# A change to a kernel

A Trainium2 kernel in raw Bass. Each change is traced through the code before it is run; then its result is given, and at the end why.

## The inputs

From the reference program:

~~~python
kernel_name = 'mk_prb_d2_jaxref_r8_cd10b5'
~~~

The reference program's inputs, by name, type and shape:

~~~text
L0_attn_x: float32 [4, 512, 256]
L0_attn_w_qkv: float32 [768, 256]
L0_attn_w_proj: float32 [256, 256]
L0_attn_b_proj: float32 [256]
L0_ffn_gate_w: float32 [16, 256]
L0_ffn_w_gate: float32 [16, 176, 256]
L0_ffn_w_up: float32 [16, 176, 256]
L0_ffn_w_down: float32 [16, 256, 176]
L1_attn_W_in: float32 [512, 256]
L1_attn_b_in: float32 [512]
L1_attn_W_out: float32 [256, 512]
L1_attn_b_out: float32 [256]
L1_attn_gamma: float32 [512]
L1_attn_beta: float32 [512]
L1_ffn_gate_weight: float32 [8, 256]
L1_ffn_w_gate: float32 [8, 176, 256]
L1_ffn_w_up: float32 [8, 176, 256]
L1_ffn_w_down: float32 [8, 256, 176]
L1_ffn_sw_gate: float32 [352, 256]
L1_ffn_sw_up: float32 [352, 256]
L1_ffn_sw_down: float32 [256, 352]
~~~

## The kernel

This version passes the check below. Parts that the changes do not touch are left out, as marked.

~~~python
import concourse.bass as bass
from concourse import mybir
from contextlib import ExitStack
P = 128
BATCH, SEQ, DIM = 4, 512, 256
KD = DIM // P
BLOCKS = SEQ // P
TILES = BLOCKS * BATCH
COLS = BATCH * P
HEAD = 32
EPS_ATTN = 1e-15
EPS_NORM = 1e-5
EPS_TOPK = 1e-20
FE = 176
E0, K0 = 16, 6
E1, K1, SHARED = 8, 2, 2
CH0 = E0 * FE // P
CH1 = -(-(E1 + SHARED) * FE // P)
CHUNKS = (CH0, CH1)
UNITS0, UNITS1 = FE // CH0, FE // (CH1 - 1)
UNITS_LAST = FE - (CH1 - 1) * UNITS1
UNITS_SHARED = P - E1 * UNITS1
SHARED_LAST = SHARED * FE - (CH1 - 1) * UNITS_SHARED
assert UNITS0 * CH0 == FE and E1 * UNITS_LAST + SHARED_LAST <= min(P, E0 * UNITS_LAST) and E0 * UNITS1 >= P
HIDDEN = 512
KH = HIDDEN // P
LANES = KH * BATCH
W_SCALE = 64.0
H_SCALE = 64.0
Y_DESCALE = 1.0 / (W_SCALE * H_SCALE)
PIECE = 768
QKV, MISC, CHUNK0, REC = 0, 2, 3, 3 + CH0
SLOTS = REC + 3
EARLY = 8
WARM_UP = 26
STEPS = 10
HALF = STEPS // 2
TICKS = -(-SEQ // STEPS)
SLOTS_T = TICKS * STEPS
SPLIT_AT = (0, 32, 64)
def build(nc, x, weights, consts, vectors, out):
    f32, f16, bf16, i32 = mybir.dt.float32, mybir.dt.float16, mybir.dt.bfloat16, mybir.dt.int32
    ALU, ACT, AX = mybir.AluOpType, mybir.ActivationFunctionType, mybir.AxisListType
    DS = bass.ds
    ctx = ExitStack()
    with ctx:
        def sb(name, shape, dt=f32):
            return ctx.enter_context(nc.sbuf_tensor(name, shape, dt))
        def sem(name):
            return ctx.enter_context(nc.semaphore(name))
        W = sb("W", [P, SLOTS, 2, PIECE], f16)
# ... lines 52 to 54 left out
        US = sb("US", [P, LANES, SLOTS_T + 8])
# ... lines 56 to 63 left out
        BD = sb("BD", [P, BATCH, 2, P])
        KS = sb("KS", [P, BATCH, 2, P // HEAD])
        rden = sb("rden", [P, BATCH * DIM // HEAD])
        zeros = sb("zeros", [P, COLS], bf16)
        sel = sb("sel", [P, 3, P], bf16)
        CS = sb("CS", [P, 3, COLS])
# ... lines 70 to 88 left out
        def scratch(n, dt=f32):
            return scr[:, n:n + 2, :].rearrange("p a n -> p (a n)").bitcast(dt)
# ... lines 91 to 97 left out
        oT = scratch(4, f16).rearrange("p (h two n) -> p h two n", h=2, two=2)
# ... lines 99 to 103 left out
        def bank(name):
            return ctx.enter_context(nc.psum_tensor(name, [P, 512], f32))
        G = bank("G")
        U = [bank("U0"), bank("U1")]
        C = bank("C")
        Y = [[bank("Y00"), bank("Y01")], [bank("Y10"), bank("Y11")]]
        SUM = P + 1
        IN_G = 2 * BATCH - 6
# ... lines 112 to 129 left out
        shifted_done = sem("shifted_done")
# ... lines 131 to 133 left out
        cwT_done = sem("cwT_done")
# ... lines 135 to 137 left out
        kvsum_masked = sem("kvsum_masked")
        q_done = sem("q_done")
        q_copied = sem("q_copied")
# ... lines 141 to 150 left out
        spread_copied = sem("spread_copied")
# ... lines 152 to 156 left out
        down_done = sem("down_done")
# ... lines 158 to 169 left out
        PHASES = [(0, j) for j in range(BLOCKS)] + [(1, j) for j in range(BLOCKS)]
        PAIRS = (CH0 // 2, CH1 // 2)
        FIRST_TICK = 7
        def chunks_before(layer, j):
            return j * CH0 if layer == 0 else BLOCKS * CH0 + j * CH1
        def tick_of(layer, j, k):
            pairs = (j * PAIRS[0] if layer == 0 else BLOCKS * PAIRS[0] + j * PAIRS[1]) + k
            return pairs - PAIRS[0] - FIRST_TICK
        def has_tick(layer, j, k):
            return 0 <= tick_of(layer, j, k) < TICKS
        def loads(layer, j, k):
            late = PAIRS[0] - 1
            if (layer, j) == (0, 0) and k < (SLOTS - EARLY) // 2:
                return 2, EARLY, 0
            if (layer, j) == (0, BLOCKS - 1) and k >= 1:
                return 1, SLOTS, 1
            if (layer, j) == (1, 0) and k < CH1 - late:
                return 1, SLOTS + late, 0
            return None
        SUM_COPY, SUM_TURN, NORM, NORM_TURN, INPUT_A, INPUT_B = 1, 2, 2, 4, 5, 6
        LOGITS, ROUTE, CW_TURN = 5, 6, 9
        LATE_CW_TURN = 4
        QUERY, DENOM, NUMER = 8, 9, 10
        O_TURN, OPEN = 0, 1
        FIRST_DENOM, FIRST_NUMER, FIRST_O_TURN, FIRST_PROJECT = 1, 2, 3, 4
        EARLY_ROUTE = (2, 4, 6)
        SPREAD = (7, 5)
        SPREAD_LAST = 3
        STATES = 6
        def stages(phase):
            layer, j = PHASES[phase]
            own, other = Y[phase % 2], Y[(phase + 1) % 2]
            front = [[] for _ in range(PAIRS[layer])]
            woven = [[] for _ in range(PAIRS[layer])]
            if phase == 0:
                front[OPEN].append(("open", (own,)))
                front[FIRST_DENOM].append(("denom", (0, other)))
                front[FIRST_NUMER].append(("numer", (0, other)))
                front[FIRST_O_TURN].append(("o_turn", (0, other)))
                front[FIRST_PROJECT].append(("project", (0, own, False)))
                for i, k in enumerate(EARLY_ROUTE):
                    woven[k].append(("route", (i + 1, 0)))
                    front[k + 2].append(("cw_turn", (i + 1, other[0])))
            elif layer == 0:
                front[O_TURN].append(("o_turn", (j, own)))
                front[OPEN].append(("project", (j, own, True)))
            else:
                front[OPEN].append(("open", (own,)))
            if phase:
                front[SUM_COPY].append(("sum_copy", (phase - 1, other)))
                front[SUM_TURN].append(("sum_turn", (phase - 1, other)))
            if 1 <= phase <= BLOCKS:
                r = BLOCKS + phase - 1
                woven[NORM].append(("norm", (phase - 1, 0)))
                woven[NORM + 1].append(("norm", (phase - 1, STEPS)))
                front[NORM_TURN].append(("norm_turn", (r, other)))
                front[LOGITS].append(("logits", (r, other[1])))
                front[INPUT_A].append(("inputs", (phase - 1, 0, other)))
                front[INPUT_B].append(("inputs", (phase - 1, 2, other)))
                woven[ROUTE].append(("route", (r, 0)))
            if phase < BLOCKS - 1:
                front[QUERY].append(("query", (phase + 1, other)))
                front[DENOM].append(("denom", (phase + 1, other)))
            if 1 <= phase < BLOCKS:
                front[CW_TURN].append(("cw_turn", (BLOCKS + phase - 1, other[1])))
            elif phase == BLOCKS + 1:
                front[LATE_CW_TURN].append(("cw_turn", (2 * BLOCKS - 1, other[1])))
            if phase < BLOCKS - 1:
                front[NUMER].append(("numer", (phase + 1, other)))
            if layer == 1:
                front[SPREAD_LAST].append(("spread", (phase, True)))
                if phase + 1 < len(PHASES):
                    front[STATES].append(("states", (j, own)))
            if phase + 1 < len(PHASES):
                front[SPREAD[layer]].append(("spread", (phase + 1, False)))
            if phase == 1:
                front[FIRST_TICK].append(("first_tick", ()))
            elif 1 < phase < BLOCKS:
                front[FIRST_TICK].append(("more_inputs", (phase,)))
            elif phase == BLOCKS + 1:
                front[0].append(("more_inputs", (BLOCKS,)))
            return front, woven
        def run_phase(eng, phase, pair, share):
            layer, j = PHASES[phase]
            front, woven = ([[s for s in at if s[0] in share] for at in table] for table in stages(phase))
            pairs = range(PAIRS[layer])
            kinds = [(has_tick(layer, j, k), loads(layer, j, k)) for k in pairs]
            def cut(k):
                return (k in (0, 1) or front[k] or woven[k] or woven[k - 1] or kinds[k] != kinds[k - 1]
                        or tick_of(layer, j, k) == 1 or (kinds[k][1] and kinds[k][1][0] == 1))
            cuts = [k for k in pairs if cut(k)] + [PAIRS[layer]]
            for a, b in zip(cuts, cuts[1:]):
                for name, args in front[a]:
                    share[name](*args)
                ticks, load = kinds[a]
                def run(k, ticks=ticks, load=load, woven=woven[a]):
                    pieces = [load[0] * (k - load[2]) + load[1] + i for i in range(load[0])] if load else []
                    pair(k, tick_of(layer, j, k) if ticks else None, pieces, woven)
                if b - a == 1:
                    run(a)
                else:
                    with eng.Fori(a, b) as k:
                        run(k)
        def after(eng, semaphore, value):
            if not isinstance(value, int) or value > 0:
                eng.wait_ge(semaphore, value)
        def slot_of(piece):
            return piece - SLOTS + CHUNK0 if isinstance(piece, int) and piece >= SLOTS else piece
        def spreads(phase, last):
            return phase + 1 + max(0, phase - BLOCKS) + last
        def spread_slot(phase, last):
            return CS[:, 2 if last else phase % 2, :]
        def states_ready(t):
            return 2 * (t // STEPS) + (1 if t % STEPS < HALF else 2)
        def head_cols(b, h):
            return slice((b * 2 + h) * (P // HEAD), (b * 2 + h + 1) * (P // HEAD))
        block = ctx.enter_context(nc.Block())
        @block.sync
        def _(sp):
            def load_x(j):
                sp.dma_start(xres[:, j, :, :], x[:, P * j:P * j + P, :].rearrange("b t d -> t b d"))\
                  .then_inc(x_loaded[j], 16)
            def load_early(s):
                sp.dma_start(early[:, s * PIECE:(s + 1) * PIECE], weights[s, :, :]).then_inc(early_loaded[s], 16)
# ... lines 294 to 317 left out
        def _(pe):
            def weight(slot, part, off):
                return W[:, DS(slot, 1), part, off:off + P].rearrange("p o n -> p (o n)")
            PRODUCTS = ((0, 0), (0, 1), (1, 0))
            def split_product(bank_, terms, start=True, stop=True):
                n, count = 0, len(PRODUCTS) * len(terms)
                for w, act in terms:
                    for wp, ap in PRODUCTS:
                        last = nc.tensor.matmul(bank_, w(wp), act(ap), start=start and n == 0,
                                                stop=stop and n == count - 1)
                        n += 1
                return last
            def norm_turn(i, pair):
                for b in range(BATCH):
                    pe.wait_ge(xn_done, BATCH * i + b + 1)
                    for kd in range(KD):
                        last = nc.tensor.transpose(pair[kd][:, b * P:(b + 1) * P], xn[:, b, kd * P:(kd + 1) * P], ident)
                last.then_inc(xn_turned, 1)
            def logits(r, bank_):
                j, experts = r % BLOCKS, (E0, E1)[r // BLOCKS]
                off = 2 * DIM + (r // BLOCKS) * KD * E0
                pe.wait_ge(xtail_done, KD * (r + 1))
                for b in range(BATCH):
                    n = 0
                    for kd in range(KD):
                        for xp in range(2):
                            for wp in range(2):
                                last = nc.tensor.matmul(
                                    bank_[:, b * experts:(b + 1) * experts], xT[:, j, kd, xp, b * P:(b + 1) * P],
                                    W[:, MISC, wp, off + kd * experts:off + (kd + 1) * experts],
                                    start=n == 0, stop=n == 4 * KD - 1)
                                n += 1
                last.then_inc(logits_done, 1)
            def cw_turn(r, bank_):
                pe.wait_ge(cw_done, r + 1)
                if r < BLOCKS:
                    pe.wait_ge(shifted_done, BLOCKS)
                if 1 < r < BLOCKS:
                    pe.wait_ge(cwT_done, r)
                for b in range(BATCH):
                    last = nc.tensor.transpose(bank_[:, :].bitcast(bf16)[:, b * P:(b + 1) * P], cw3[:, b, :], identb[:, :])
                last.then_inc(cw_turned, 1)
            def query(j, pair):
                if j == 0:
                    pe.wait_ge(xtail_done, KD * BLOCKS)
                elif j == 1:
                    pe.wait_ge(cwT_done, BLOCKS)
                else:
                    pe.wait_ge(u_copied, KH * (j - 1))
                    pe.wait_ge(shifted_done, BLOCKS + j - 1)
                for h in range(2):
                    split_product(pair[h][:, :], [
                        (lambda p_, kd=kd: W[:, QKV + kd, p_, h * P:(h + 1) * P],
                         lambda p_, kd=kd: xT[:, j, kd, p_, :]) for kd in range(KD)]).then_inc(q_done, 1)
            def denom(j, pair):
                pe.wait_ge(q_copied, 2 * (j + 1))
                for b in range(BATCH):
                    for h in range(2):
                        last = nc.tensor.matmul(pair[0][:, head_cols(b, h)], qT[h][:, b * P:(b + 1) * P], KS[:, b, h, :],
                                                start=True, stop=True)
                last.then_inc(den_done, 1)
            def numer(j, pair):
                pe.wait_ge(rden_done, j + 1)
                if j >= 2:
                    pe.wait_ge(cwT_done, BLOCKS + j - 1)
                for b in range(BATCH):
                    for h in range(2):
                        at = (b % 2) * DIM + h * P
                        last = nc.tensor.matmul(pair[b // 2][:, at:at + P], qT[h][:, b * P:(b + 1) * P], BD[:, b, h, :],
                                                start=True, stop=True)
                    if b % 2:
                        last.then_inc(num_done, 1)
            def o_turn(j, pair):
                pe.wait_ge(o_done, 2 * (j + 1))
                for h in range(2):
                    for b in range(BATCH):
                        last = nc.tensor.transpose(pair[h][:, b * P:(b + 1) * P], otok[:, b, h * P:(h + 1) * P], ident)
                    last.then_inc(o_turned, 1)
            def project(j, pair, opens):
                pe.wait_ge(otail_done, 2 * (j + 1))
                for dh in range(KD):
                    split_product(pair[dh][:, :], [
                        (lambda p_, h=h: W[:, MISC, p_, h * DIM + dh * P:h * DIM + (dh + 1) * P],
                         lambda p_, h=h: oT[:, h, p_, :]) for h in range(2)], start=opens, stop=False)
            def open_sum(pair):
                pe.wait_ge(kvsum_masked, 2 * 2 * BATCH)
                for dh in range(KD):
                    nc.tensor.matmul(pair[dh][:, :], zeros[:, 0:P], zeros[:, :], start=True, stop=False)
            def states(j, pair):
                pe.wait_ge(states_out, states_ready(P * (j + 1)))
                for dh in range(KD):
                    def w_out(c, dh=dh):
                        slot, off = (REC + c, HIDDEN) if c < 2 else (REC + 2, (c - 2) * DIM)
                        return lambda p_: W[:, slot, p_, off + dh * P:off + (dh + 1) * P]
                    split_product(pair[dh][:, :], [
                        (w_out(c), lambda p_, c=c: US16[:, BATCH * c:BATCH * (c + 1), P * j + 1:P * j + P + 1, p_])
                        for c in range(KH)], start=False, stop=False)
            def sum_turn(phase, pair):
                pe.wait_ge(y_copied, KD * (phase + 1))
                for half in range(2):
                    for b in range(2):
                        for dh in range(KD):
                            at = b * DIM + dh * P
                            last = nc.tensor.transpose(pair[half][:, at:at + P],
                                                       yT[dh][:, (2 * half + b) * P:(2 * half + b + 1) * P], ident)
                    last.then_inc(y_turned, 1)
            def inputs(j, c0, pair):
                pe.wait_ge(xtail_done, KD * (BLOCKS + j + 1))
                if c0:
                    pe.wait_ge(u_copied, KH * j + c0)
                if j == 0:
                    pe.wait_ge(pieces_split, SLOTS)
                for c in range(c0, c0 + 2):
                    if c == 1:
                        pe.wait_ge(shifted_done, BLOCKS + j + 1)
                    split_product(pair[c - c0][:, :], [
                        (lambda p_, kd=kd: W[:, REC + kd, p_, c * P:(c + 1) * P],
                         lambda p_, kd=kd: xT[:, j, kd, p_, :]) for kd in range(KD)]).then_inc(u_done, 1)
            def spread(phase, last):
                pe.wait_ge(cwT_done, phase + 1)
                after(pe, spread_copied, spreads(phase, last) - 1)
                nc.tensor.matmul(C[:, :], sel[:, 2 if last else phase // BLOCKS, :],
                                 cwT[:, phase // BLOCKS, phase % BLOCKS, :], start=True, stop=True).then_inc(spread_done, 1)
            share = {"spread": spread, "o_turn": o_turn, "project": project, "open": open_sum, "cw_turn": cw_turn,
                     "sum_turn": sum_turn, "norm_turn": norm_turn, "inputs": inputs, "logits": logits,
                     "query": query, "denom": denom, "numer": numer, "states": states}
            def keys_values(j, b):
                t = BATCH * j + b
                after(pe, kv_copied, t - 1)
                pe.wait_ge(xhead_done, KD * (j + 1))
                n = 0
                for xp, wp in PRODUCTS:
                    if b == 0 and xp == 1:
                        pe.wait_ge(xtail_done, KD * (j + 1))
                    for kd in range(KD):
                        last = nc.tensor.matmul(U[b % 2][:, :], xT[:, j, kd, xp, b * P:(b + 1) * P],
                                                W[:, QKV + kd, wp, DIM:3 * DIM], start=n == 0, stop=n == KD * 3 - 1)
                        n += 1
                last.then_inc(kv_done, 1)
            def add_keys_values(j, b):
                pe.wait_ge(kv_copied, BATCH * j + b + 1)
                for h in range(2):
                    last = nc.tensor.matmul(kvsum[2 * b + h], kr[b % 2][:, h * P:(h + 1) * P], vx[b % 2][:, h, :],
                                            start=False, stop=j == BLOCKS - 1, skip_group_check=True)
                return last
# ... lines 463 to 470 left out
            before = None
            for j in range(BLOCKS):
                for b in range(BATCH):
                    if b == 1:
                        after(pe, shifted_done, j)
                        logits(j, C)
                    if b == 2 and j + 1 < BLOCKS:
                        norm_turn(j + 1, Y[1])
                    keys_values(j, b)
                    if before:
                        add_keys_values(*before)
                    before = (j, b)
            add_keys_values(*before).then_inc(kvsum_done, 1)
# ... lines 484 to 487 left out
            def gate_up(layer, j, c, a):
                n = chunks_before(layer, j) + c
                slot = CHUNK0 + c
                if (layer, j) == (0, 0):
                    pe.wait_ge(pieces_split, c + CHUNK0 + 1)
                if (layer, j) == (1, 0):
                    pe.wait_ge(pieces_split, c + SLOTS + 1)
                def product(bank_, off):
                    return split_product(bank_[:, :], [
                        (lambda p_, kd=kd: weight(slot, p_, off + kd * P),
                         lambda p_, kd=kd: xT[:, j, kd, p_, :]) for kd in range(KD)])
                if (layer, j) == (0, 0):
                    pe.wait_ge(kvsum_masked, 2 * IN_G)
                after(pe, silu_done, n)
                product(G, 0).then_inc(gate_done, 1)
                after(pe, gated_done, n - 1)
                product(U[a], KD * P).then_inc(up_done, 1)
            def down(phase, c, a, stop=False):
                layer, j = PHASES[phase]
                pe.wait_ge(htail_done, chunks_before(layer, j) + c + 1)
                act = (hh, hl)
                for dh in range(KD):
                    last = split_product(Y[phase % 2][dh][:, :], [
                        (lambda p_: weight(CHUNK0 + c, p_, 2 * KD * P + dh * P), lambda p_: act[p_][:, a, :])],
                        start=False, stop=stop)
                last.then_inc(down_done, 1)
            def last_down(phase, a):
                down(phase, CHUNKS[PHASES[phase][0]] - 2 + a, a, stop=a == 1)
            for phase, (layer, j) in enumerate(PHASES):
                def pair(k, tick, pieces, woven):
                    for a in range(2):
                        gate_up(layer, j, 2 * k + a, a)
                        if not isinstance(k, int) or k:
                            down(phase, 2 * k + a - 2, a)
                        elif phase:
                            last_down(phase - 1, a)
                run_phase(pe, phase, pair, share)
            last_down(len(PHASES) - 1, 0)
            states(BLOCKS - 1, Y[(len(PHASES) - 1) % 2])
            last_down(len(PHASES) - 1, 1)
            sum_turn(len(PHASES) - 1, Y[(len(PHASES) - 1) % 2])
        @block.scalar
        def _(act):
            def split_head(slot, src):
                nc.scalar.activation(W[:, DS(slot, 1), 0, :].rearrange("p o n -> p (o n)"), src, ACT.Copy,
                                     scale=W_SCALE).then_inc(heads_split, 1)
            def split_early(s):
                act.wait_ge(early_loaded[s], 16)
                split_head(s, early[:, s * PIECE:(s + 1) * PIECE])
            def split_staged(piece, a):
                act.wait_ge(stage_loaded[a], 8 * (piece - EARLY - a) + 16)
                if isinstance(piece, int) and piece >= SLOTS:
                    act.wait_ge(down_done, (BLOCKS - 1) * CH0 + piece - SLOTS + 1)
                split_head(slot_of(piece), stage[:, a, :])
            def norm_turn(i, pair):
                act.wait_ge(xn_turned, i + 1)
                for kd in range(KD):
                    nc.scalar.activation(xT[:, i % BLOCKS, kd, 0, :], pair[kd][:, :], ACT.Copy).then_inc(xhead_done, 1)
            def logits(r, bank_):
                act.wait_ge(shifted_done, r + 1)
                g = gexp[:, r % BLOCKS, :, 0:(E0, E1)[r // BLOCKS]]
                nc.scalar.activation(g, g, ACT.Exp, scale=1.0 / W_SCALE).then_inc(exp_done, 1)
            def cw_turn(r, bank_):
                act.wait_ge(cw_turned, r + 1)
                nc.scalar.activation(cwT[:, r // BLOCKS, r % BLOCKS, :], bank_[:, :].bitcast(bf16)[:, 0:COLS], ACT.Copy)\
                  .then_inc(cwT_done, 1)
            def query(j, pair):
                for h in range(2):
                    act.wait_ge(q_done, 2 * j + h + 1)
                    nc.scalar.activation(qT[h], pair[h][:, :], ACT.Relu, scale=1.0 / W_SCALE).then_inc(q_copied, 1)
            def o_turn(j, pair):
                for h in range(2):
                    act.wait_ge(o_turned, 2 * j + h + 1)
                    nc.scalar.activation(oT[:, h, 0, :], pair[h][:, :], ACT.Copy, scale=H_SCALE).then_inc(ohead_done, 1)
            def sum_copy(phase, pair):
                layer, j = PHASES[phase]
                act.wait_ge(down_done, chunks_before(layer, j) + CHUNKS[layer])
                for dh in range(KD):
                    bias = vec[:, 3 * KH + layer * KD + dh:3 * KH + layer * KD + dh + 1]
                    nc.scalar.activation(yT[dh], pair[dh][:, :], ACT.Identity, bias=bias, scale=Y_DESCALE)\
                      .then_inc(y_copied, 1)
            def inputs(j, c0, pair):
                for c in range(c0, c0 + 2):
                    act.wait_ge(u_done, KH * j + c + 1)
                    nc.scalar.activation(US[:, BATCH * c:BATCH * (c + 1), P * j:P * (j + 1)],
                                         pair[c - c0][:, :].rearrange("p (b t) -> p b t", b=BATCH), ACT.Identity,
                                         bias=ubias[:, c:c + 1], scale=1.0 / W_SCALE).then_inc(u_copied, 1)
            def first_tick():
                nc.scalar.activation(ring[:, 0, 0::2], gam[:, 0::2], ACT.Copy).then_inc(state_done, 1)
            def spread(phase, last):
                act.wait_ge(spread_done, spreads(phase, last))
                used = phase if last else phase - 1
                if used > 0:
                    act.wait_ge(h_done, chunks_before(*PHASES[used]))
                nc.scalar.activation(spread_slot(phase, last), C[:, :], ACT.Copy).then_inc(spread_copied, 1)
            share = {"spread": spread, "norm_turn": norm_turn, "logits": logits, "cw_turn": cw_turn, "query": query, "o_turn": o_turn,
                     "sum_copy": sum_copy, "inputs": inputs, "first_tick": first_tick}
            for s in reversed(range(CHUNK0)):
                split_early(s)
            norm_turn(0, Y[1])
            act.wait_ge(ones_made, 1)
            for j in range(BLOCKS):
                for b in range(BATCH):
                    if b == 2 and j + 1 < BLOCKS:
                        norm_turn(j + 1, Y[1])
                    act.wait_ge(kv_done, BATCH * j + b + 1)
                    nc.scalar.activation(kr[b % 2], U[b % 2][:, 0:DIM], ACT.Relu, scale=1.0 / W_SCALE)
                    nc.scalar.activation(vx[b % 2][:, :, 0:P], U[b % 2][:, DIM:2 * DIM].rearrange("p (h e) -> p h e", h=2),
                                         ACT.Copy, scale=1.0 / W_SCALE).then_inc(kv_copied, 1)
                if j:
# ... lines 598 to 605 left out
            def silu(n, a):
                act.wait_ge(gate_done, n + 1)
                after(act, gated_done, n - 1)
                nc.scalar.activation(sg[a], G[:, :], ACT.Silu, scale=1.0 / W_SCALE).then_inc(silu_done, 1)
            def h_head(n, a):
                act.wait_ge(h_done, n + 1)
                nc.scalar.activation(hh[:, a, :], h32[a], ACT.Copy).then_inc(hhead_done, 1)
            def step(tick, i):
                if tick is None:
                    return
                if i == HALF - 1:
                    after(act, states_out, 2 * tick)
                if i == STEPS - 1:
                    act.wait_ge(states_out, 2 * tick + 1)
                act.wait_ge(z_done, STEPS * tick + i + 1)
                nc.scalar.activation(ring[:, (i + 1) % STEPS, 0::2], zbuf[:, 1::2], ACT.Tanh).then_inc(state_done, 1)
            for phase, (layer, j) in enumerate(PHASES):
                def pair(k, tick, pieces, woven):
                    n = chunks_before(layer, j) + 2 * k
                    for a in range(2):
                        step(tick, HALF * a)
                        silu(n + a, a)
                        for i in range(1, HALF - 1):
                            step(tick, HALF * a + i)
                        if a or phase or not isinstance(k, int) or k:
                            h_head(n + a - 1, 1 - a)
                        step(tick, HALF * a + HALF - 1)
                    for a, piece in enumerate(pieces):
                        split_staged(piece, piece % 2 if len(pieces) == 1 else a)
                run_phase(act, phase, pair, share)
            n = chunks_before(*PHASES[-1]) + CHUNKS[1]
            act.wait_ge(down_done, n - 2)
            h_head(n - 1, 1)
            sum_copy(len(PHASES) - 1, Y[(len(PHASES) - 1) % 2])
        @block.vector
        def _(dve):
            ordered = [0]
            def mark(ins):
                ordered[0] += 1
                return ins.then_inc(dve_order, 1)
            def settle():
                dve.wait_ge(dve_order, ordered[0])
            def norm(j, part):
                if part in (0, 4, 5, 6, 7, 8, 9, 10, 11):
                    settle()
                if part < BATCH:
                    mark(nc.vector.bn_stats(stats[:, part, :], xres[:, j, part, :]))
                elif part == 4:
                    for b in range(BATCH):
                        mark(nc.vector.bn_aggr(mv[:, b, :], stats[:, b, :]))
                elif part == 5:
                    mark(nc.vector.tensor_scalar(var[:, :], mv[:, :, 1], EPS_NORM, None, ALU.add))
                elif part == 6:
                    mark(nc.vector.tensor_scalar(guess[:, :], var[:, :].bitcast(i32), 1, None, ALU.logical_shift_right))
                    mark(nc.vector.tensor_scalar(half_var[:, :], var[:, :], -0.5, None, ALU.mult))
                elif part == 7:
                    mark(nc.vector.tensor_scalar(rstd[:, :].bitcast(i32), guess[:, :], -1.0, float(0x5F3759DF),
                                                 ALU.mult, ALU.add))
                elif part < 11:
                    mark(nc.vector.tensor_tensor(var[:, :], rstd[:, :], rstd[:, :], ALU.mult))
                    settle()
                    mark(nc.vector.tensor_tensor(var[:, :], var[:, :], half_var[:, :], ALU.mult))
                    settle()
                    mark(nc.vector.scalar_tensor_tensor(out=rstd[:, :], in0=var[:, :], scalar=1.5, in1=rstd[:, :],
                                                        op0=ALU.add, op1=ALU.mult))
                elif part < 11 + BATCH:
                    b = part - 11
                    nc.vector.tensor_scalar(xn[:, b, :], xres[:, j, b, :], mv[:, b, 0:1], rstd[:, b:b + 1],
                                            ALU.subtract, ALU.mult).then_inc(xn_done, 1)
            def norm_turn(i, pair):
                for kd in range(KD):
                    dve.wait_ge(xhead_done, KD * i + kd + 1)
                    nc.vector.tensor_tensor(xT[:, i % BLOCKS, kd, 1, :], pair[kd][:, :], xT[:, i % BLOCKS, kd, 0, :],
                                            ALU.subtract).then_inc(xtail_done, 1)
            def split_tail(slot, count, src):
                dve.wait_ge(heads_split, count + 1)
                dst = W[:, DS(slot, 1), :, :].rearrange("p o h n -> p (o h) n")
                nc.vector.scalar_tensor_tensor(out=dst[:, 1, :], in0=src, scalar=W_SCALE, in1=dst[:, 0, :],
                                               op0=ALU.mult, op1=ALU.subtract).then_inc(pieces_split, 1)
            def logits(r, bank_):
                E = (E0, E1)[r // BLOCKS]
                lg = bank_[:, 0:BATCH * E].rearrange("p (b e) -> p b e", e=E)
                dve.wait_ge(logits_done, r + 1)
                settle()
                if r:
                    dve.wait_ge(shifted_done, r)
                mark(nc.vector.tensor_reduce(gmax[:, :], lg, AX.X, ALU.max))
                settle()
                nc.vector.tensor_tensor(gexp[:, r % BLOCKS, :, 0:E], lg, gmax[:, :].unsqueeze(2).broadcast_to([P, BATCH, E]),
                                        ALU.subtract).then_inc(shifted_done, 1)
            def route(r, part):
                layer = r // BLOCKS
                E, K = ((E0, K0), (E1, K1))[layer]
# ... lines 699 to 703 left out
                def split_part(n):
                    piece = cw3[:, :, SPLIT_AT[n]:SPLIT_AT[n] + E]
                    if n == 2:
                        nc.vector.tensor_copy(piece, cw).then_inc(cw_done, 1)
                        return
                    mark(nc.vector.tensor_copy(piece, cw))
                    settle()
                    mark(nc.vector.tensor_tensor(cw, cw, piece, ALU.subtract))
# ... lines 712 to 754 left out
            def denom(j, pair):
                dve.wait_ge(den_done, j + 1)
                settle()
                if j:
                    dve.wait_ge(o_done, 2 * j)
                mark(nc.vector.tensor_scalar(rden[:, :], pair[0][:, 0:BATCH * DIM // HEAD], EPS_ATTN, None, ALU.add))
                settle()
                nc.vector.reciprocal(rden[:, :], rden[:, :]).then_inc(rden_done, 1)
            def numer(j, pair):
                dve.wait_ge(rden_done, j + 1)
                heads = 2 * DIM // HEAD
                for half in range(2):
                    dve.wait_ge(num_done, 2 * j + half + 1)
                    nc.vector.tensor_tensor(
                        otok[:, 2 * half:2 * half + 2, :].rearrange("p b (h e) -> p (b h) e", e=HEAD),
                        pair[half][:, :].rearrange("p (h e) -> p h e", e=HEAD),
                        rden[:, half * heads:(half + 1) * heads].unsqueeze(2).broadcast_to([P, heads, HEAD]),
                        ALU.mult).then_inc(o_done, 1)
            def o_turn(j, pair):
                for h in range(2):
                    dve.wait_ge(ohead_done, 2 * j + h + 1)
                    nc.vector.scalar_tensor_tensor(out=oT[:, h, 1, :], in0=pair[h][:, :], scalar=H_SCALE, in1=oT[:, h, 0, :],
                                                   op0=ALU.mult, op1=ALU.subtract).then_inc(otail_done, 1)
            def sum_turn(phase, pair):
                j = PHASES[phase][1]
                for half in range(2):
                    dve.wait_ge(y_turned, 2 * phase + half + 1)
                    nc.vector.tensor_tensor(xres[:, j, 2 * half:2 * half + 2, :], xres[:, j, 2 * half:2 * half + 2, :],
                                            pair[half][:, :].rearrange("p (b d) -> p b d", b=2), ALU.add)\
                      .then_inc(x_added, 1)
                if phase < BLOCKS:
                    dve.wait_ge(x_added, 2 * (phase + 1))
            share = {"logits": logits, "route": route, "denom": denom, "numer": numer, "o_turn": o_turn,
                     "sum_turn": sum_turn, "norm": norm, "norm_turn": norm_turn}
            def block_stats(j):
                dve.wait_ge(x_loaded[j], 16)
                for part in range(BATCH):
                    norm(j, part)
            mark(nc.vector.memset(gam[:, :], 0.0))
            for n in range(2):
                mark(nc.vector.memset(vx[n][:, :, P:SUM], 1.0))
            block_stats(0)
            dve.wait_ge(consts_loaded, 32)
            for b in range(BATCH):
                mark(nc.vector.tensor_copy(gam[:, :].rearrange("p (c b two) -> p c b two", b=BATCH, two=2)[:, :, b, 1],
                                           vec[:, 0:KH]))
            mark(nc.vector.tensor_tensor(ubias[:, :], vec[:, KH:2 * KH], vec[:, 2 * KH:3 * KH], ALU.add))
            settle()
            nc.vector.tensor_copy(identb[:, :], ident).then_inc(ones_made, 1)
            for j in range(BLOCKS):
                for part in range(BATCH, 11 + BATCH):
                    if part == 11:
                        after(dve, xn_turned, j)
                    norm(j, part)
                if j == 0:
                    for s in reversed(range(MISC)):
                        split_tail(s, MISC - s, early[:, s * PIECE:(s + 1) * PIECE])
                    norm_turn(0, Y[1])
                    block_stats(1)
                else:
# ... lines 815 to 820 left out
            logits(BLOCKS - 1, C)
            dve.wait_ge(kvsum_done, 1)
            for g in reversed(range(2 * BATCH)):
                b, h, kv = g // 2, g % 2, kvsum[g]
                nc.vector.tensor_tensor(BD[:, b, h, :], mask, kv[:, 0:P], ALU.mult).then_inc(kvsum_masked, 1)
                nc.vector.tensor_tensor(KS[:, b, h, :], mask[:, ::HEAD], kv[:, P:SUM].broadcast_to([P, P // HEAD]),
                                        ALU.mult).then_inc(kvsum_masked, 1)
            dve.wait_ge(pieces_split, EARLY)
            mark(nc.vector.memset(US[:, :, SEQ:SLOTS_T + 8], 0.0))
            def step(tick, i):
                if tick is None:
                    return
                if i % HALF == 0:
                    dve.wait_ge(u_in_ring, 2 * tick + i // HALF + 1)
                dve.wait_ge(state_done, STEPS * tick + i + 1)
                nc.vector.tensor_tensor_scan(zbuf[:, :], gam[:, :], ring[:, i, :], 0.0, ALU.mult, ALU.add)\
                  .then_inc(z_done, 1)
            def gated(n, a):
                dve.wait_ge(silu_done, n + 1)
                dve.wait_ge(up_done, n + 1)
                after(dve, htail_done, n - 1)
                nc.vector.tensor_tensor(h32[a], sg[a], U[a][:, :], ALU.mult).then_inc(gated_done, 1)
            def routed(phase, last, n, a):
                dve.wait_ge(gated_done, n + 1)
                dve.wait_ge(spread_copied, spreads(phase, last))
                nc.vector.tensor_tensor(h32[a], h32[a], spread_slot(phase, last), ALU.mult).then_inc(h_done, 1)
            for phase, (layer, j) in enumerate(PHASES):
                def pair(k, tick, pieces, woven):
                    def step_and(i):
                        step(tick, i)
                        for name, (block_, first) in woven:
                            share[name](block_, first + i)
# ... lines 853 to 871 left out
            def split_tail(s, heads, n):
                scaled = early[:, s * PIECE:(s + 1) * PIECE]
                pool.wait_ge(heads_split, heads + 1)
                nc.gpsimd.tensor_scalar(scaled, scaled, W_SCALE, None, ALU.mult).then_inc(early_scaled, 1)
                pool.wait_ge(early_scaled, n + 1)
                if n == 1:
                    pool.wait_ge(pieces_split, CHUNK0)
                nc.gpsimd.tensor_tensor(W[:, s, 1, :], scaled, W[:, s, 0, :], ALU.subtract).then_inc(pieces_split, 1)
# ... lines 880 to 898 left out
            def h_tail(n, a):
                pool.wait_ge(hhead_done, n + 1)
                nc.gpsimd.tensor_tensor(hl[:, a, :], h32[a], hh[:, a, :], ALU.subtract).then_inc(htail_done, 1)
            def rows_of(half, which):
                return ring[:, half * HALF:(half + 1) * HALF, which::2].rearrange("p r l -> p l r")
            def take_u(tick, half):
                nc.gpsimd.tensor_copy(rows_of(half, 1), US[:, :, DS(STEPS * tick + half * HALF, HALF)]).then_inc(u_in_ring, 1)
            def keep_states(tick, half):
                span = US16[:, :, DS(STEPS * tick + half * HALF, HALF), :]
                kept = state_scaled[:, half, :, :]
                nc.gpsimd.tensor_tensor(kept, rows_of(half, 0), h_scale[:, :, :], ALU.mult).then_inc(state_scaled_done, 1)
                pool.wait_ge(state_scaled_done, 2 * tick + half + 1)
                nc.gpsimd.tensor_copy(span[:, :, :, 0], kept).then_inc(state_head, 1)
                pool.wait_ge(state_head, 2 * tick + half + 1)
                nc.gpsimd.tensor_tensor(span[:, :, :, 1], kept, span[:, :, :, 0], ALU.subtract)\
                  .then_inc(states_out, 1)
            def first_tick():
                pool.wait_ge(u_copied, KH)
                take_u(0, 0)
            def more_inputs(blocks):
                pool.wait_ge(u_copied, KH * blocks)
# ... lines 920 to 937 left out
def kernel(**inputs):
# ... lines 939 to 942 left out
    def over_rows(m):
        t = np.ascontiguousarray(m.T)
        return t.reshape(t.shape[0] // P, P, t.shape[1])
    def chunk_rows(parts, chunks, last):
        rows = np.full((chunks, P), -1)
        at, at_last = 0, 0
        for first, count, units in parts:
            full = chunks - last
            rows[:full, at:at + units] = first + np.arange(full * units).reshape(full, units)
            at += units
            rest = count - full * units
            if rest:
                rows[full, at_last:at_last + rest] = first + full * units + np.arange(rest)
                at_last += rest
        return rows
    def chunk_pieces(gates, ups, downs, rows):
        res = np.zeros((len(rows), P, PIECE), gates.dtype)
        for c, units in enumerate(rows):
            gate, up, down = (np.where(units[:, None] < 0, m.dtype.type(0), m[units]) for m in (gates, ups, downs))
            for i, m in enumerate((gate, up)):
                t = over_rows(m)
                for kd in range(KD):
                    res[c, :, (i * KD + kd) * P:(i * KD + kd + 1) * P] = t[kd]
            res[c, :, 2 * KD * P:] = down
        return res
    def rows_of_down(w):
        return np.swapaxes(w, 1, 2).reshape(-1, DIM)
# ... lines 970 to 976 left out
    last = np.zeros((P, PIECE), qkv.dtype)
# ... lines 978 to 987 left out
    def column(v):
        return v.reshape(-1, P).T
# ... lines 990 to 996 left out
    aps = [nc.dram_tensor(n, v.shape, f32, kind="ExternalInput").ap() for n, v in arrays.items()]
    out = nc.dram_tensor("out", x.shape, f32, kind="ExternalOutput").ap()
# ... lines 999 to 1002 left out
~~~

## The check

Each version is built for the chip and then run in the instruction-level simulator with its race detector on. The run must end, and the outputs must be finite and agree with the reference within bounds. A version can fail by a data race, a semaphore race, a deadlock, NaN or inf, wrong values, a read of memory that it has not written, or a refusal by the build. The simulator fills memory that was never written with NaN and refuses most reads of bytes that still belong to an earlier tile.

## Change 1, to the kernel above

~~~diff
--- before.py
+++ after.py
@@ -187,13 +187,13 @@
                 return 1, SLOTS + late, 0
             return None
         SUM_COPY, SUM_TURN, NORM, NORM_TURN, INPUT_A, INPUT_B = 1, 2, 2, 4, 5, 6
-        LOGITS, ROUTE, CW_TURN = 5, 6, 9
+        LOGITS, ROUTE, CW_TURN = 5, 6, 8
         LATE_CW_TURN = 4
-        QUERY, DENOM, NUMER = 8, 9, 10
-        O_TURN, OPEN = 0, 1
+        QUERY, DENOM, NUMER = 7, 8, 9
+        O_TURN, PROJECT = 0, 2
         FIRST_DENOM, FIRST_NUMER, FIRST_O_TURN, FIRST_PROJECT = 1, 2, 3, 4
         EARLY_ROUTE = (2, 4, 6)
-        SPREAD = (7, 5)
+        SPREAD = (9, 5)
         SPREAD_LAST = 3
         STATES = 6
         def stages(phase):
@@ -202,22 +202,20 @@
             front = [[] for _ in range(PAIRS[layer])]
             woven = [[] for _ in range(PAIRS[layer])]
             if phase == 0:
-                front[OPEN].append(("open", (own,)))
                 front[FIRST_DENOM].append(("denom", (0, other)))
                 front[FIRST_NUMER].append(("numer", (0, other)))
                 front[FIRST_O_TURN].append(("o_turn", (0, other)))
-                front[FIRST_PROJECT].append(("project", (0, own, False)))
+                front[FIRST_PROJECT].append(("project", (0, own)))
                 for i, k in enumerate(EARLY_ROUTE):
                     woven[k].append(("route", (i + 1, 0)))
-                    front[k + 2].append(("cw_turn", (i + 1, other[0])))
+                    front[k + 2].append(("cw_turn", (i + 1, C)))
             elif layer == 0:
                 front[O_TURN].append(("o_turn", (j, own)))
-                front[OPEN].append(("project", (j, own, True)))
-            else:
-                front[OPEN].append(("open", (own,)))
             if phase:
                 front[SUM_COPY].append(("sum_copy", (phase - 1, other)))
                 front[SUM_TURN].append(("sum_turn", (phase - 1, other)))
+            if 1 <= phase < BLOCKS:
+                front[PROJECT].append(("project", (j, own)))
             if 1 <= phase <= BLOCKS:
                 r = BLOCKS + phase - 1
                 woven[NORM].append(("norm", (phase - 1, 0)))
@@ -231,9 +229,9 @@
                 front[QUERY].append(("query", (phase + 1, other)))
                 front[DENOM].append(("denom", (phase + 1, other)))
             if 1 <= phase < BLOCKS:
-                front[CW_TURN].append(("cw_turn", (BLOCKS + phase - 1, other[1])))
+                front[CW_TURN].append(("cw_turn", (BLOCKS + phase - 1, C)))
             elif phase == BLOCKS + 1:
-                front[LATE_CW_TURN].append(("cw_turn", (2 * BLOCKS - 1, other[1])))
+                front[LATE_CW_TURN].append(("cw_turn", (2 * BLOCKS - 1, C)))
             if phase < BLOCKS - 1:
                 front[NUMER].append(("numer", (phase + 1, other)))
             if layer == 1:
@@ -277,6 +275,14 @@
             return piece - SLOTS + CHUNK0 if isinstance(piece, int) and piece >= SLOTS else piece
         def spreads(phase, last):
             return phase + 1 + max(0, phase - BLOCKS) + last
+        def turned_before(phase, last):
+            if phase > BLOCKS + 1:
+                return 2 * BLOCKS
+            return min(2 * BLOCKS - 1, BLOCKS + phase - 1) if phase else 1
+        def spread_before(r):
+            if r == 2 * BLOCKS - 1:
+                return spreads(BLOCKS + 1, True)
+            return max(0, r - BLOCKS + 2) if r >= BLOCKS else min(r, 1)
         def spread_slot(phase, last):
             return CS[:, 2 if last else phase % 2, :]
         def states_ready(t):
@@ -350,19 +356,16 @@
                 last.then_inc(logits_done, 1)
             def cw_turn(r, bank_):
                 pe.wait_ge(cw_done, r + 1)
-                if r < BLOCKS:
-                    pe.wait_ge(shifted_done, BLOCKS)
-                if 1 < r < BLOCKS:
-                    pe.wait_ge(cwT_done, r)
+                pe.wait_ge(shifted_done, BLOCKS)
+                after(pe, cwT_done, r)
+                after(pe, spread_copied, spread_before(r))
                 for b in range(BATCH):
                     last = nc.tensor.transpose(bank_[:, :].bitcast(bf16)[:, b * P:(b + 1) * P], cw3[:, b, :], identb[:, :])
                 last.then_inc(cw_turned, 1)
             def query(j, pair):
                 if j == 0:
                     pe.wait_ge(xtail_done, KD * BLOCKS)
-                elif j == 1:
-                    pe.wait_ge(cwT_done, BLOCKS)
-                else:
+                elif j > 1:
                     pe.wait_ge(u_copied, KH * (j - 1))
                     pe.wait_ge(shifted_done, BLOCKS + j - 1)
                 for h in range(2):
@@ -371,6 +374,8 @@
                          lambda p_, kd=kd: xT[:, j, kd, p_, :]) for kd in range(KD)]).then_inc(q_done, 1)
             def denom(j, pair):
                 pe.wait_ge(q_copied, 2 * (j + 1))
+                if j == 0:
+                    pe.wait_ge(kvsum_masked, 2 * 2 * BATCH)
                 for b in range(BATCH):
                     for h in range(2):
                         last = nc.tensor.matmul(pair[0][:, head_cols(b, h)], qT[h][:, b * P:(b + 1) * P], KS[:, b, h, :],
@@ -378,8 +383,6 @@
                 last.then_inc(den_done, 1)
             def numer(j, pair):
                 pe.wait_ge(rden_done, j + 1)
-                if j >= 2:
-                    pe.wait_ge(cwT_done, BLOCKS + j - 1)
                 for b in range(BATCH):
                     for h in range(2):
                         at = (b % 2) * DIM + h * P
@@ -393,16 +396,12 @@
                     for b in range(BATCH):
                         last = nc.tensor.transpose(pair[h][:, b * P:(b + 1) * P], otok[:, b, h * P:(h + 1) * P], ident)
                     last.then_inc(o_turned, 1)
-            def project(j, pair, opens):
+            def project(j, pair):
                 pe.wait_ge(otail_done, 2 * (j + 1))
                 for dh in range(KD):
                     split_product(pair[dh][:, :], [
                         (lambda p_, h=h: W[:, MISC, p_, h * DIM + dh * P:h * DIM + (dh + 1) * P],
-                         lambda p_, h=h: oT[:, h, p_, :]) for h in range(2)], start=opens, stop=False)
-            def open_sum(pair):
-                pe.wait_ge(kvsum_masked, 2 * 2 * BATCH)
-                for dh in range(KD):
-                    nc.tensor.matmul(pair[dh][:, :], zeros[:, 0:P], zeros[:, :], start=True, stop=False)
+                         lambda p_, h=h: oT[:, h, p_, :]) for h in range(2)], start=False, stop=False)
             def states(j, pair):
                 pe.wait_ge(states_out, states_ready(P * (j + 1)))
                 for dh in range(KD):
@@ -434,11 +433,11 @@
                         (lambda p_, kd=kd: W[:, REC + kd, p_, c * P:(c + 1) * P],
                          lambda p_, kd=kd: xT[:, j, kd, p_, :]) for kd in range(KD)]).then_inc(u_done, 1)
             def spread(phase, last):
-                pe.wait_ge(cwT_done, phase + 1)
+                pe.wait_ge(cwT_done, turned_before(phase, last))
                 after(pe, spread_copied, spreads(phase, last) - 1)
                 nc.tensor.matmul(C[:, :], sel[:, 2 if last else phase // BLOCKS, :],
                                  cwT[:, phase // BLOCKS, phase % BLOCKS, :], start=True, stop=True).then_inc(spread_done, 1)
-            share = {"spread": spread, "o_turn": o_turn, "project": project, "open": open_sum, "cw_turn": cw_turn,
+            share = {"spread": spread, "o_turn": o_turn, "project": project, "cw_turn": cw_turn,
                      "sum_turn": sum_turn, "norm_turn": norm_turn, "inputs": inputs, "logits": logits,
                      "query": query, "denom": denom, "numer": numer, "states": states}
             def keys_values(j, b):
@@ -474,7 +473,7 @@
                     if b == 1:
                         after(pe, shifted_done, j)
                         logits(j, C)
-                    if b == 2 and j + 1 < BLOCKS:
+                    if b == (2 if j else 3) and j + 1 < BLOCKS:
                         norm_turn(j + 1, Y[1])
                     keys_values(j, b)
                     if before:
@@ -502,14 +501,14 @@
                 product(G, 0).then_inc(gate_done, 1)
                 after(pe, gated_done, n - 1)
                 product(U[a], KD * P).then_inc(up_done, 1)
-            def down(phase, c, a, stop=False):
+            def down(phase, c, a, start=False, stop=False):
                 layer, j = PHASES[phase]
                 pe.wait_ge(htail_done, chunks_before(layer, j) + c + 1)
                 act = (hh, hl)
                 for dh in range(KD):
                     last = split_product(Y[phase % 2][dh][:, :], [
                         (lambda p_: weight(CHUNK0 + c, p_, 2 * KD * P + dh * P), lambda p_: act[p_][:, a, :])],
-                        start=False, stop=stop)
+                        start=start, stop=stop)
                 last.then_inc(down_done, 1)
             def last_down(phase, a):
                 down(phase, CHUNKS[PHASES[phase][0]] - 2 + a, a, stop=a == 1)
@@ -518,7 +517,8 @@
                     for a in range(2):
                         gate_up(layer, j, 2 * k + a, a)
                         if not isinstance(k, int) or k:
-                            down(phase, 2 * k + a - 2, a)
+                            first = isinstance(k, int) and (k, a) == (1, 0)
+                            down(phase, 2 * k + a - 2, a, start=first)
                         elif phase:
                             last_down(phase - 1, a)
                 run_phase(pe, phase, pair, share)
@@ -588,7 +588,7 @@
             act.wait_ge(ones_made, 1)
             for j in range(BLOCKS):
                 for b in range(BATCH):
-                    if b == 2 and j + 1 < BLOCKS:
+                    if b == (2 if j else 3) and j + 1 < BLOCKS:
                         norm_turn(j + 1, Y[1])
                     act.wait_ge(kv_done, BATCH * j + b + 1)
                     nc.scalar.activation(kr[b % 2], U[b % 2][:, 0:DIM], ACT.Relu, scale=1.0 / W_SCALE)
@@ -645,7 +645,7 @@
                 return ins.then_inc(dve_order, 1)
             def settle():
                 dve.wait_ge(dve_order, ordered[0])
-            def norm(j, part):
+            def norm(j, part, weaving=True):
                 if part in (0, 4, 5, 6, 7, 8, 9, 10, 11):
                     settle()
                 if part < BATCH:
@@ -670,6 +670,8 @@
                                                         op0=ALU.add, op1=ALU.mult))
                 elif part < 11 + BATCH:
                     b = part - 11
+                    if weaving and b == 0:
+                        dve.wait_ge(down_done, chunks_before(*PHASES[j + 1]) + 3)
                     nc.vector.tensor_scalar(xn[:, b, :], xres[:, j, b, :], mv[:, b, 0:1], rstd[:, b:b + 1],
                                             ALU.subtract, ALU.mult).then_inc(xn_done, 1)
             def norm_turn(i, pair):
@@ -789,7 +791,7 @@
             def block_stats(j):
                 dve.wait_ge(x_loaded[j], 16)
                 for part in range(BATCH):
-                    norm(j, part)
+                    norm(j, part, False)
             mark(nc.vector.memset(gam[:, :], 0.0))
             for n in range(2):
                 mark(nc.vector.memset(vx[n][:, :, P:SUM], 1.0))
@@ -805,7 +807,7 @@
                 for part in range(BATCH, 11 + BATCH):
                     if part == 11:
                         after(dve, xn_turned, j)
-                    norm(j, part)
+                    norm(j, part, False)
                 if j == 0:
                     for s in reversed(range(MISC)):
                         split_tail(s, MISC - s, early[:, s * PIECE:(s + 1) * PIECE])
~~~

### Trace

1. The hunks, in order.
   - Constants: `CW_TURN` 9→8, `QUERY, DENOM, NUMER` 8,9,10→7,8,9, `SPREAD[0]` 7→9. `OPEN` goes and `PROJECT = 2` is new.
   - `stages`: the opening zero matmuls are gone, `project` moves to front[2] in phases 1-3, and every printed `cw_turn` targets bank `C`.
   - New helpers `turned_before` and `spread_before`.
   - PE `cw_turn`, `query`, `denom`, `numer`, `project`, `spread`: waits on `shifted_done`, `cwT_done`, `spread_copied`, `kvsum_masked` change.
   - Prologue: `norm_turn(1)` moves from b==2 to b==3 on PE and ACT.
   - `down` gains `start`, true at (k,a)==(1,0).
   - DVE `norm` gains a `down_done` wait before `xn` is written.

2. Sizes: CH0 = 16*176/128 = 22, CH1 = ceil(13.75) = 14, so PAIRS = (11, 7). The largest layer 0 index used is 9 and the largest layer 1 index is 6, so all fit.

3. Is the new start issued exactly once per Y bank and phase? It needs `isinstance(k, int)` at k=1. `cut` always cuts at 1. Front[2] holds `numer` in phase 0 and `sum_turn` in every later phase, so 2 is a cut too and k=1 is run with a Python integer. `split_product` gives start only to n==0, for each dh separately. `project` (k=2, or k=4 in phase 0) and `states` (k=6, or after the loop in the last phase) come later with start=False and accumulate. By the Trainium skill's page "PSUM — Partial Sum Buffer", a start clears the whole bank's bits and overwrites. Nothing wanted is in the bank yet, since project now follows chunk 0. The sum is unchanged.

4. Does that start destroy something still being read? Phase 0: Y[0] evidently holds six kvsum groups (their mapping is left out). `denom(0)` at front[1] now waits `kvsum_masked` ≥ 16, the count 8*2 of the DVE loop, ahead of pair 1 on the same PE queue. G keeps its own wait of 4 in `gate_up`.
   Phases 1-3: `o_turn` writes own at front[0]; ACT and DVE read it. The down at k=1 has no `otail_done` wait. It waits `htail_done` ≥ 23 in phase 1. That needs Pool after `hhead_done` 23, after `h_done` 23 from DVE `routed`, queued behind DVE `o_turn`; ACT's `h_head` is likewise behind ACT's `o_turn`. PSUM's page calls those queues strict FIFO, and the increments are attached to engine instructions. Both reads have ended.
   Phases 4-7: own was `other` one phase earlier. Its last readers (inputs, logits, sum_turn) sit on ACT and DVE before this phase's silu and gated work, so the same chain covers them.

5. Bank C now carries logits, turns and spreads. By hand:
   - r=1,2,3 at phase 0 k=4,6,8: `shifted_done` 4, `cwT_done` r, `spread_copied` 1. Spread 0 is in left-out prologue lines.
   - spread(1), k=9: `turned_before` = min(7,4) = 4, `spread_copied` 1.
   - phase 1: cw_turn(4) waits cwT 4 and spread_copied 2; spread(2) waits cwT 5 and copied 2.
   - phase 3: cw_turn(6) waits copied 4; spread(4) waits cwT 7.
   - phase 4: spread(4,True) waits 7 and 5; spread(5) waits 7 and 6.
   - phase 5: spread(5,True) waits 7 and 7; cw_turn(7) waits copied `spreads(5,True)` = 8; spread(6) waits 8 and 8.
   Each writer waits for exactly the ACT reads issued before it, and no value exceeds what earlier stages produce. ACT takes stages from the same table, in the same order, so no cycle forms here.

6. Is `cw_done` available at k=8? Route(r) is woven at pair 6 with parts 0..9. DVE pair 6 needs gate and up of chunks up to 13, which PE has issued before front[8]. No hang. The route body is partly left out.

7. Query one pair earlier: in phase 1, query(2) at k=7 waits `u_copied` 4 and `shifted_done` 5. Inputs at 5 and 6 give 4, logits(4) at 5 gives 5. Query(1) in phase 0 has no wait now. Y[1]'s previous content is o_turn(0), read by ACT and DVE; PE `project(0)` at k=4 waited `otail_done` 2. The old turn in other[0] is gone. Numer's dropped wait guarded only the turn in other[1]; its banks are covered by `q_copied` and `rden_done`.

8. Project now follows `sum_turn`, so `y_turned` no longer orders its oT reads before DVE writes in the shared `scr`. Is `xn` protected? Part 11 runs in pair 3 (first=10, i=1) and waits `down_done` ≥ base+3. Downs at k=1 give base+2; the third is c=2 in PE pair 2, after project at front[2]. So the count implies that project completed. Can it hang? DVE reaches pair 3 after gated work of chunk base+5, whose `up` follows that down on PE. It has already been issued. For j=3 the base is 88, wait 91, in phase 4. Prologue calls pass False.
   Might `yT` overlay oT (its line is left out)? ACT's `sum_copy` waits only for the previous phase's last down, which precedes project in both versions, so an overlap would already have raced.

9. Prologue shift: PE issues kv(0,2), then norm_turn(1), then kv(0,3); ACT copies kv 2, then turns, then waits for kv 4. The orders match. kv(0,3) needs `kv_copied` 2, which ACT posts before its turn. DVE lines 815-820 are left out, yet need `xhead_done` and `logits_done`, both reachable.

10. Emptying front[10] creates Fori(9,11) in phases 1 and 2, with ticks 2,3 and 13,14. Is a register k with ticks new? Phase 6 already runs Fori(3,5) with ticks, so the body builds dynamically. The boundary tick 1 stays cut. In phase 0, `loads` ends at k=10 ((28-8)//2 = 10), so 9 and 10 are separate. CS reuse: ACT's spread waits h_done at the start of the current phase, releasing the slot of parity phase+1.

11. Weighing: no failure was found. The riskiest new access is the start=True down into a bank just read by `o_turn`; it is closed by `pe.wait_ge(htail_done, chunks_before(layer, j) + c + 1)` through FIFO ACT and DVE queues. The next is `xn` over `oT`, closed by the new `down_done` wait. The remaining doubt lies in unseen aliases and prologue lines. The forecast is a pass.

Verdict before the run: it passes the check (chance of passing: 86 in 100).

### Result

The version passed the check.

## Why change 1 passed

A near version failed with a data race:

~~~text
RaceCondition: Single-core race (core 0)
READ(KS) without proper synchronization with prior op WRITE(KS) which is DVE instruction #163, but this READ is only synchronized with DVE instructions through #151.
Prior Instruction I-7996 : DVE TensorTensor out=[dt.float32@KS_set:[[32, 128], [1, 4]]] in=[dt.float32@cst_set+128:[[256, 128], [32, 4]], dt.float32@Y00_set+128:[[512, 128], [0, 4]]] op=AluOpType.mult  update:S[kvsum_masked]++1
[cut]
~~~

From that version to this one:

~~~diff
--- before.py
+++ after.py
@@ -375,4 +375,6 @@
             def denom(j, pair):
                 pe.wait_ge(q_copied, 2 * (j + 1))
+                if j == 0:
+                    pe.wait_ge(kvsum_masked, 2 * 2 * BATCH)
                 for b in range(BATCH):
                     for h in range(2):
@@ -517,6 +519,4 @@
                         if not isinstance(k, int) or k:
                             first = isinstance(k, int) and (k, a) == (1, 0)
-                            if first and phase == 0:
-                                pe.wait_ge(kvsum_masked, 2 * 2 * BATCH)
                             down(phase, 2 * k + a - 2, a, start=first)
                         elif phase:
~~~

The change deletes `open_sum`. In phase 0 that stage stood in the same front slot as `denom`, ahead of it, and its `pe.wait_ge(kvsum_masked, 2 * 2 * BATCH)` also protected the read of `KS`. `denom` still runs at `FIRST_DENOM` = 1, before pair 1. The version holds because `denom` now carries that wait under `if j == 0:`. The value 16 equals all the DVE increments: 8 groups, two each.

The near version had the wait only before the first `down` of phase 0, inside pair 1, after `denom` had been issued. The printed PE wait before that point is `pe.wait_ge(kvsum_masked, 2 * IN_G)`, which is 4. The message agrees: the `KS` write is DVE #163 and the reader is synchronized through #151. That gap of 12 equals 16 - 4, and the write at `KS` offset 0 is that of group 0, the last in `reversed(range(2 * BATCH))`. The message's reader is cut; it is likely the `denom` matmul.

The rule is the message's: a cross-engine read must be ordered after the write. In the passing version the wait also precedes the starting `down` on the same queue, so it covers the Y[0] bank that the masking reads.

On a chip. No chip run of this version is shown, and a pass in the simulator leaves that open.

The trace in hindsight. The forecast was right. Step 4 decided it: it placed the wait of 16 "ahead of pair 1 on the same PE queue", though it argued from the Y[0] banks and never named `KS`, the buffer in the near version's race. Step 10 is false for ACT: "Emptying front[10] creates Fori(9,11)". ACT's share has no `numer`, and the old `cw_turn` cut at 9, so ACT already ran that loop in phases 1 and 2. Step 1 lists `project` among the stages whose waits change; its wait on `otail_done` is unchanged, and only its place and start flag change. The other counts checked hold: 23 in step 4, 8 for `spreads(5,True)` in step 5, 91 in step 8. Left-out lines carried part of steps 4 (kvsum map), 5 (spread 0), 6 (route), 8 (`yT`) and 9 (DVE prologue); the pass settles those doubts for the simulator only.

To carry over. When a stage that looks like mere bank opening is removed, list every later read on that queue that relied on its wait, and put the wait before the first of them (here the `KS` read in `denom`), not just before the operation that replaces the stage.
